# FP8 rounding done in place in the quantised-activation buffers, with the freed scratch used as a residual buffer and the residual reload schedule rearranged

A Trainium2 kernel in raw Bass, reviewed for correctness before it was run.

## The reference

~~~python
import numpy as np
import jax
import jax.numpy as jnp
def _softmax(x, axis=-1):
    return jax.nn.softmax(x, axis=axis)
def _gelu(x):
    return jax.nn.gelu(x, approximate=True)
def _silu(x):
    return jax.nn.silu(x)
def _sigmoid(x):
    return jax.nn.sigmoid(x)
def _layernorm(x, axis=-1, eps=1e-05):
    m = jnp.mean(x, axis=axis, keepdims=True)
    v = jnp.var(x, axis=axis, keepdims=True)
    return (x - m) / jnp.sqrt(v + eps)
def _scatter_add(tgt, idx, src, axis=0):
    return tgt.at[idx].add(src)
def _segment_sum(src, seg, n):
    return jax.ops.segment_sum(src, seg, n)
kernel_name = 'mk_adaln_ffn_d1_seqx_r2_b68b1d'
def setup_inputs(seed: int=0):
    np.random.seed(seed)
    _w = jnp.asarray
    def _rec_inputs():
        import jax
        import jax.numpy as jnp
        _rk = jax.random.key(seed)
        x = -0.0002928 + 1 * jax.random.normal(jax.random.fold_in(_rk, 1), (8, 1024, 512), jnp.float32)
        _lenS = 1024 - jax.random.randint(jax.random.fold_in(_rk, 7), (8,), 0, max(1, 1024 // 4) + 1, jnp.int32)
        _lenS2 = 1024 - jax.random.randint(jax.random.fold_in(_rk, 8), (8,), 0, max(1, 1024 // 4) + 1, jnp.int32)
        cond_1024 = -0.00356592 + 0.997978 * jax.random.normal(jax.random.fold_in(_rk, 11), (8, 512), jnp.float32)
        return (x, cond_1024)
    x, cond_1024 = _rec_inputs()
    def _L0_cond_setup():
        import jax, jax.numpy as jnp
        import numpy as np
        B, T, D = (128, 32, 512)
        ADA, INTER, RANK = (512, 512, 8)
        LN_EPS = 1e-05
        def _layernorm(x, g, b):
            mu = jnp.mean(x, axis=-1, keepdims=True)
            var = jnp.var(x, axis=-1, keepdims=True)
            return (x - mu) * jax.lax.rsqrt(var + LN_EPS) * g + b
        key = jax.random.key(seed)
        ks = jax.random.split(key, 9)
        return {'x': jax.random.normal(ks[0], (B, T, D), dtype=jnp.float32), 'ada_emb': jax.random.normal(ks[1], (B, ADA), dtype=jnp.float32), 'base_layer': jax.random.normal(ks[2], (D, D), dtype=jnp.float32), 'w1': jax.random.normal(ks[3], (ADA, INTER), dtype=jnp.float32) * 0.02, 'b1': jnp.zeros((INTER,), dtype=jnp.float32), 'w2': jax.random.normal(ks[4], (INTER, 2 * D * RANK), dtype=jnp.float32) * 0.02, 'b2': jnp.zeros((2 * D * RANK,), dtype=jnp.float32), 'ln_g': jnp.ones((ADA,), dtype=jnp.float32), 'ln_b': jnp.zeros((ADA,), dtype=jnp.float32)}
    _L0_cond_all = _L0_cond_setup()
    _L0_cond_in = {k: v for k, v in _L0_cond_all.items() if k in ('base_layer', 'w1', 'b1', 'w2', 'b2', 'ln_g', 'ln_b')}
    del _L0_cond_all
    def _L0_ffn_setup():
        import jax, jax.numpy as jnp
        import numpy as np
        FP8_MAX = 448.0
        def quant_fp8(x):
            amax = jnp.max(jnp.abs(x)).astype(jnp.float32)
            scale = jnp.minimum(FP8_MAX / jnp.maximum(amax, 1e-12), FP8_MAX)
            x_fp8 = jnp.clip(x * scale, -FP8_MAX, FP8_MAX).astype(jnp.float8_e4m3fn)
            return (x_fp8, 1.0 / scale)
        key = jax.random.key(seed)
        k1, k2, k3 = jax.random.split(key, 3)
        B, S, IN, OUT = (4, 4096, 512, 512)
        input = jax.random.normal(k1, (B, S, IN), dtype=jnp.float32)
        bound = 1.0 / np.sqrt(IN)
        weight = jax.random.uniform(k2, (OUT, IN), dtype=jnp.float32, minval=-bound, maxval=bound)
        bias = jax.random.uniform(k3, (OUT,), dtype=jnp.float32, minval=-bound, maxval=bound)
        return {'input': input, 'weight': weight, 'bias': bias}
    _L0_ffn_all = _L0_ffn_setup()
    _L0_ffn_in = {k: v for k, v in _L0_ffn_all.items() if k in ('weight', 'bias')}
    del _L0_ffn_all
    return {'x': x, 'cond_1024': cond_1024, 'L0_cond_base_layer': _L0_cond_in['base_layer'], 'L0_cond_w1': _L0_cond_in['w1'], 'L0_cond_b1': _L0_cond_in['b1'], 'L0_cond_w2': _L0_cond_in['w2'], 'L0_cond_b2': _L0_cond_in['b2'], 'L0_cond_ln_g': _L0_cond_in['ln_g'], 'L0_cond_ln_b': _L0_cond_in['ln_b'], 'L0_ffn_weight': _L0_ffn_in['weight'], 'L0_ffn_bias': _L0_ffn_in['bias']}
def reference(x, cond_1024, L0_cond_base_layer, L0_cond_w1, L0_cond_b1, L0_cond_w2, L0_cond_b2, L0_cond_ln_g, L0_cond_ln_b, L0_ffn_weight, L0_ffn_bias):
    import jax
    import jax.numpy as jnp
    def _L0_cond_ref(x, ada_emb, base_layer, w1, b1, w2, b2, ln_g, ln_b):
        import jax, jax.numpy as jnp
        import numpy as np
        B, T, D = (128, 32, 512)
        ADA, INTER, RANK = (512, 512, 8)
        LN_EPS = 1e-05
        def _layernorm(x, g, b):
            mu = jnp.mean(x, axis=-1, keepdims=True)
            var = jnp.var(x, axis=-1, keepdims=True)
            return (x - mu) * jax.lax.rsqrt(var + LN_EPS) * g + b
        b, t, d = x.shape
        ae = _layernorm(ada_emb, ln_g, ln_b)
        h = jax.nn.gelu(ae @ w1 + b1, approximate=False)
        xw = h @ w2 + b2
        x_a, x_b = jnp.split(xw, 2, axis=-1)
        x_a = x_a.reshape(b, d, RANK)
        x_b = x_b.reshape(b, d, RANK)
        layer = base_layer[None, :, :] + jnp.einsum('bdr,bkr->bdk', x_a, x_b)
        out = jnp.einsum('btc,bco->bto', x, layer)
        return x + out
    def _L0_ffn_ref(input, weight, bias):
        import jax, jax.numpy as jnp
        import numpy as np
        FP8_MAX = 448.0
        def quant_fp8(x):
            amax = jnp.max(jnp.abs(x)).astype(jnp.float32)
            scale = jnp.minimum(FP8_MAX / jnp.maximum(amax, 1e-12), FP8_MAX)
            x_fp8 = jnp.clip(x * scale, -FP8_MAX, FP8_MAX).astype(jnp.float8_e4m3fn)
            return (x_fp8, 1.0 / scale)
        prev_shape = input.shape
        x2d = input.reshape(-1, weight.shape[1])
        w_fp8, w_scale = quant_fp8(weight)
        x_fp8, x_scale = quant_fp8(x2d)
        acc = jnp.matmul(x_fp8.astype(jnp.float32), w_fp8.astype(jnp.float32).T)
        out2d = (acc * (x_scale * w_scale) + bias).astype(jnp.bfloat16)
        out = out2d.reshape(*prev_shape[:-1], weight.shape[0]).astype(input.dtype)
        return out
    x = x + _L0_ffn_ref(_L0_cond_ref(x, cond_1024, L0_cond_base_layer, L0_cond_w1, L0_cond_b1, L0_cond_w2, L0_cond_b2, L0_cond_ln_g, L0_cond_ln_b), L0_ffn_weight, L0_ffn_bias)
    return x
_drawn_inputs = setup_inputs
def setup_inputs(seed=0):
    import zlib
    import numpy as np
    out = dict(_drawn_inputs(seed))
    spreads = {'L0_cond_b1': (0.0, 0.1),
     'L0_cond_b2': (0.0, 0.1),
     'L0_cond_ln_g': (1.0, 0.2),
     'L0_cond_ln_b': (0.0, 0.385)}
    factors = {'L0_ffn_bias': 29.165}
    for name, (base, spread) in spreads.items():
        noise = np.random.default_rng([zlib.crc32(name.encode()), seed]).standard_normal(out[name].shape)
        drawn = base * np.exp(spread * noise) if base else spread * noise
        out[name] = jnp.asarray(drawn.astype(out[name].dtype))
    for name, factor in factors.items():
        out[name] = (out[name] * factor).astype(out[name].dtype)
    return out
~~~

## The kernel before

This version passed the check below.

~~~python
import concourse.bass as bass
from concourse import mybir
from contextlib import ExitStack
B, T, D = 8, 1024, 512
RANK = 8
P = 128
KC = D // P
N = 512
HALVES = T // N
CHUNK = KC * N
SIDES = 2
SLICES = SIDES * RANK
WHOLE = [5, 10]
SPLIT = [n for n in range(SLICES) if n not in WHOLE]
BR = B * RANK
QUAD = 32
PER_STACK = QUAD // RANK
STACKS = B // PER_STACK
LN_EPS = 1e-5
FP8_MAX = 448.0
HALF_STEP = 8.0
KEEP_MASK = -16
TO_SMALLEST_STEP = 1.5 * 2.0 ** (23 - 9)
def adaln_ffn(nc, x, cond, base, w1, b1, w2, b2, ln_g, ln_b, w, bias, out):
    f32, f32r, bf16, i16 = mybir.dt.float32, mybir.dt.float32r, mybir.dt.bfloat16, mybir.dt.int16
    ALU, ACT, AX = mybir.AluOpType, mybir.ActivationFunctionType, mybir.AxisListType
    LAST = B - 1
    ctx = ExitStack()
    with ctx:
        def sb(name, shape, dt, scope=ctx):
            return scope.enter_context(nc.sbuf_tensor(name, shape, dt))
        def sem(name):
            return ctx.enter_context(nc.semaphore(name))
        y = sb("y", [P, B, KC, T], f32)
        w_q = sb("w_q", [P, KC, D], bf16)
        ident = sb("ident", [P, P], f32)
        ones_row = sb("ones_row", [1, P], f32)
        rank_mask = sb("rank_mask", [P, B], f32)
        b1_col = sb("b1_col", [P, KC], f32)
        g_col = sb("g_col", [P, KC], f32)
        lb_col = sb("lb_col", [P, KC], f32)
        bias_col = sb("bias_col", [P, KC], f32)
        tile_max = sb("tile_max", [P, 2 * B * HALVES + 1], f32)
        part_max = sb("part_max", [P, 1], f32)
        w_part_max = sb("w_part_max", [P, 1], f32)
        w_max = sb("w_max", [P, 1], f32)
        all_max = sb("all_max", [1, 1], f32)
        sc = sb("sc", [P, 10], f32)
        w_scale, w_unscale, y_scale, unscale = (sc[:, n:n + 1] for n in (2, 3, 6, 8))
        w1_sb = y[:, LAST, 0:2, :].rearrange("p a (k n) -> p (a k) n", n=D)
        cond_sb = y[0:B, LAST, 2, 0:D]
        early = ExitStack()
        with early:
            h_spread = sb("h_spread", [P, KC, RANK, P], f32r, early)
            b2_sb = sb("b2_sb", [RANK, SIDES, D], f32, early)
            spread_b2 = sb("spread_b2", [RANK, B, RANK], f32, early)
            spread_rows = sb("spread_rows", [P, STACKS, P // QUAD, QUAD], f32, early)
            ae = sb("ae", [B, D], f32, early)
            bands = sb("bands", [P, P // QUAD, STACKS, PER_STACK], f32, early)
            h_whole = sb("h_whole", [P, KC, len(WHOLE), BR], f32, early)
            ln_stats = sb("ln_stats", [B, nc.vector.BN_STATS_DIM], f32, early)
            ln_mv = sb("ln_mv", [B, nc.vector.BN_AGGR_DIM], f32, early)
            ln_s = sb("ln_s", [B, 3], f32, early)
            ae_t = sb("ae_t", [P, KC, B], f32, early)
            h_t = sb("h_t", [P, KC, B], f32, early)
            h_hi = sb("h_hi", [P, KC, B], f32r, early)
        mid = ExitStack()
        with mid:
            layer_hi = sb("layer_hi", [P, KC, D], f32r, mid)
            layer_lo = sb("layer_lo", [P, KC, D], f32r, mid)
            layer_sum = [sb(f"layer_sum{g}", [P, KC, D // 2], f32, mid) for g in range(2)]
            products = layer_sum[0][:, :, :].rearrange("p (s a) n -> p s (a n)", s=SIDES)
            base_sb = sb("base_sb", [P, KC, D], f32, mid)
            a_stack = sb("a_stack", [P, STACKS, D], f32r, mid)
            b_stack = sb("b_stack", [P, STACKS, D], f32r, mid)
            a_own = sb("a_own", [P, D], f32r, mid)
            part_hi, part_lo = zip(*[[sb(f"part_{which}{n}", [P, KC, N], f32r, mid) for which in ("hi", "lo")]
                                     for n in range(2)])
        late = ExitStack()
        with late:
            scaled = sb("scaled", [P, 2, T], f32, late)
            ffn = [scaled[:, j // 2, T // 2 * (j % 2):T // 2 * (j % 2 + 1)].bitcast(bf16) for j in range(KC)]
            pattern = sb("pattern", [P, 2, 2 * T], i16, late)
            resid_a = sb("resid_a", [P, 3, 2, T], f32, late)
            head = sb("head", [P, N], f32, late)
            resid_b = sb("resid_b", [P, 2, 2, T], f32, late)
            y_q = [sb(f"y_q{n}", [P, KC, T], bf16, late) for n in range(2)]
        ps = ctx.enter_context(nc.psum_tensor("ps", [P, 8, N], f32))
        ps_t, ps_h = ps[:, 0, :], ps[:, 1, :]
        PRODUCT_BANK = 4
        FACTOR_BANK = (6, 2)
        ps_bcast, ps_row = ps[:, 4, 0:1], ps[0:1, 4, P:2 * P]
        cond_in = sem("cond_in")
        small_in = sem("small_in")
        w1_in = sem("w1_in")
        b2_in = sem("b2_in")
        base_in = sem("base_in")
        w_in = sem("w_in")
        w2_in = [sem(f"w2_in{n}") for n in range(4)]
        x_in = [sem(f"x_in{n}") for n in range(2)]
        x0_in = sem("x0_in")
        resid_in = [sem(f"resid_in{n}") for n in range(2)]
        consts = sem("consts")
        spread_steps = sem("spread_steps")
        own = sem("own")
        ln_var = sem("ln_var")
        ln_std = sem("ln_std")
        ae_ready = sem("ae_ready")
        ae_moved = sem("ae_moved")
        ae_t_ready = sem("ae_t_ready")
        h_sum = sem("h_sum")
        h_ready = sem("h_ready")
        spread_ready = sem("spread_ready")
        w2_hi = sem("w2_hi")
        w2_lo = sem("w2_lo")
        w2_used = sem("w2_used")
        product_kept = sem("product_kept")
        factor_mm = sem("factor_mm")
        stack_hi = sem("stack_hi")
        stack_lo = sem("stack_lo")
        spread_zero = sem("spread_zero")
        head_kept = sem("head_kept")
        base_ready = sem("base_ready")
        own_ready = sem("own_ready")
        layer_mm = sem("layer_mm")
        layer_summed = sem("layer_summed")
        layer_hi_ready = sem("layer_hi_ready")
        layer_lo_ready = sem("layer_lo_ready")
        x_hi = sem("x_hi")
        x_lo = sem("x_lo")
        y_mm = sem("y_mm")
        y_last_bank = sem("y_last_bank")
        y_kept = sem("y_kept")
        y_maxed = sem("y_maxed")
        wait_carrier = sem("wait_carrier")
        w_part_ready = sem("w_part_ready")
        w_max_ready = sem("w_max_ready")
        w_scale_ready = sem("w_scale_ready")
        w_scaled = sem("w_scaled")
        w_steps = sem("w_steps")
        w_q_ready = sem("w_q_ready")
        max_steps = sem("max_steps")
        part_max_ready = sem("part_max_ready")
        max_row = sem("max_row")
        all_max_ready = sem("all_max_ready")
        max_bcast = sem("max_bcast")
        scale_ready = sem("scale_ready")
        unscale_ready = sem("unscale_ready")
        y_scaled = sem("y_scaled")
        q_rounded = sem("q_rounded")
        q_cut = sem("q_cut")
        q_ready = sem("q_ready")
        ffn_mm = sem("ffn_mm")
        ffn_ready = sem("ffn_ready")
        added = sem("added")
        stored = sem("stored")
        def high_half(ap):
            return ap.bitcast(i16).rearrange("p k (n two) -> p k n two", two=2)[:, :, :, 1]
        def w2_slice(n):
            return y[:, n // 2, 2 * (n % 2):2 * (n % 2) + 2, :].rearrange("p a (k n) -> p (a k) n", n=N)
        def w2_half(n, j):
            return w2_slice(n)[:, 2 * j:2 * j + 2, :]
        w_stage = y[:, LAST, 0:2, :]
        w_pattern = y[:, LAST, 2:3, :].rearrange("p a n -> p (a n)").bitcast(i16).rearrange("p (k n) -> p k n", k=2)
        def resid(t, h):
            if isinstance(t, int) and t == 0:
                return y[:, LAST, 2 * h:2 * h + 2, :]
            if isinstance(t, int) and 2 * t + h < 7:
                half = 2 * t + h - 2
                return resid_a[:, half, :, :] if half < 3 else resid_b[:, half - 3, :, :]
            return y[:, t - 3, 0:2, :] if h else y[:, t - 4, 2:4, :]
        A_DONE = 9
        block = ctx.enter_context(nc.Block())
        @block.sync
        def _(sp):
            sp.dma_start(cond_sb, cond).then_inc(cond_in, 16)
            sp.dma_start(w1_sb, w1).then_inc(w1_in, 16)
            for dst, src in ((g_col[:, :], ln_g), (lb_col[:, :], ln_b),
                             (b1_col[:, :], b1), (bias_col[:, :], bias)):
                sp.dma_start(dst, src).then_inc(small_in, 16)
            sp.dma_start(b2_sb[:, :, :], b2).then_inc(b2_in, 16)
            for n in range(4):
                sp.dma_start(w2_slice(n), w2[n]).then_inc(w2_in[n], 16)
            for n in range(4, SLICES):
                sp.wait_ge(w2_in[n % 4], 16 * (n // 4))
                if n == SLICES - 2:
                    sp.wait_ge(spread_ready, 1)
                sp.dma_start(w2_slice(n), w2[n]).then_inc(w2_in[n % 4], 16)
            sp.wait_ge(w2_used, 4)
            sp.dma_start(y[:, 0, :, 0:N], x[0, :, :, 0:N]).then_inc(x_in[0], 16)
            sp.wait_ge(w2_used, 2 * WHOLE[-1] + 2)
            sp.dma_start(base_sb[:, :, :], base).then_inc(base_in, 16)
            sp.dma_start(y[:, 0, :, N:T], x[0, :, :, N:T]).then_inc(x0_in, 16)
            def load_x(b, par, before):
                sp.wait_ge(w2_used, 4 * b + 4)
                if before is not None:
                    sp.wait_ge(x_in[par], before)
                sp.dma_start(y[:, b, :, :], x[b]).then_inc(x_in[par], 16)
            load_x(1, 1, None)
            sp.wait_ge(w2_used, 2 * SLICES)
            sp.dma_start(w_stage, w).then_inc(w_in, 16)
            for b in range(2, B):
                if b == LAST:
                    sp.wait_ge(w_q_ready, 1)
                load_x(b, b % 2, 16 * (b // 2))
            sp.wait_ge(layer_hi_ready, 2 * B)
            sp.wait_ge(layer_lo_ready, 2 * B)
            def load_resid(t, h):
                sp.dma_start(resid(t, h), x[t - 1, :, 2 * h:2 * h + 2, :]).then_inc(resid_in[t % 2], 16)
            load_resid(1, 0)
            load_resid(1, 1)
            load_resid(2, 0)
            sp.wait_ge(y_mm, 4 * LAST + 2)
            load_resid(2, 1)
            sp.wait_ge(resid_in[1], 32)
            load_resid(3, 0)
            for t in range(B):
                if t + 3 < B:
                    sp.wait_ge(q_rounded, KC * (t + 1) + 2)
                    load_resid(t + 3, 1)
                if t + 4 < B:
                    sp.wait_ge(q_rounded, KC * (t + 1) + 4)
                    sp.wait_ge(resid_in[t % 2], 16 * (t + 2 + t % 2))
                    load_resid(t + 4, 0)
                size = 1 if t in (0, LAST) else 2
                for j in range(0, KC, size):
                    sp.wait_ge(added, 4 * t + j + size)
                    sp.dma_start(out[t - 1 if t else LAST, :, j:j + size, :],
                                 resid(t, j // 2)[:, j % 2:j % 2 + size, :]).then_inc(stored, 16)
            sp.wait_ge(stored, 16 * (2 * (B - 2) + 2 * KC))
        @block.gpsimd
        def _(pool):
            pool.memset(ident[:, :], 0.0).then_inc(consts, 1)
            pool.memset(ones_row[:, :], 1.0).then_inc(consts, 1)
            pool.memset(bands[:, :, :, :], 1.0).then_inc(consts, 1)
            pool.memset(spread_b2[:, :, :], 0.0).then_inc(spread_steps, 1)
            pool.memset(spread_rows[:, :, :, :], 0.0).then_inc(spread_steps, 1)
            pool.wait_ge(consts, 3)
            pool.affine_select(out=ident[:, :], in_=ident[:, :], compare_op=ALU.not_equal, fill=1.0, base=0,
                               pattern=[[-1, P]], channel_multiplier=1).then_inc(consts, 1)
            pool.memset(h_spread[:, :, :, :].bitcast(f32), 0.0).then_inc(spread_zero, 1)
            pool.memset(h_whole[:, :, :, :], 0.0).then_inc(spread_zero, 1)
            pool.affine_select(out=bands[:, :, :, :], in_=bands[:, :, :, :], compare_op=ALU.is_ge, fill=0.0,
                               base=0, pattern=[[-QUAD, P // QUAD], [0, STACKS], [-RANK, PER_STACK]],
                               channel_multiplier=1).then_inc(consts, 1)
            pool.wait_ge(consts, 5)
            pool.affine_select(out=bands[:, :, :, :], in_=bands[:, :, :, :], compare_op=ALU.is_ge, fill=0.0,
                               base=RANK - 1, pattern=[[QUAD, P // QUAD], [0, STACKS], [RANK, PER_STACK]],
                               channel_multiplier=-1).then_inc(consts, 1)
            pool.wait_ge(spread_steps, 2)
            pool.affine_select(out=spread_b2[:, :, :], in_=spread_b2[:, :, :], compare_op=ALU.not_equal, fill=1.0,
                               base=0, pattern=[[0, B], [-1, RANK]], channel_multiplier=1)\
                .then_inc(spread_steps, 1)
            for part in range(2):
                pool.wait_ge(spread_steps, 3 + part)
                pool.affine_select(out=spread_rows[:, :, :, :], in_=spread_rows[:, :, :, :],
                                   compare_op=ALU.not_equal, fill=1.0, base=-BR * part,
                                   pattern=[[-QUAD, STACKS], [0, P // QUAD], [-1, QUAD]], channel_multiplier=1)\
                    .then_inc(spread_steps, 1)
            pool.wait_ge(w_part_ready, 1)
            pool.partition_all_reduce(w_max[:, :], w_part_max[:, :], P, bass.bass_isa.ReduceOp.max)\
                .then_inc(w_max_ready, 1)
        @block.scalar
        def _(act):
            act.wait_ge(ln_var, 1)
            act.activation(ln_s[:, 1:2], ln_s[:, 0:1], ACT.Sqrt).then_inc(ln_std, 1)
            def split_w2(i):
                n = SPLIT[i]
                act.wait_ge(w2_in[n % 4], 16 * (n // 4 + 1))
                for j in range(2):
                    if i >= 2:
                        act.wait_ge(w2_used, 2 * SPLIT[i - 2] + j + 1)
                    act.activation(part_hi[i % 2][:, 2 * j:2 * j + 2, :], w2_half(n, j), ACT.Copy).then_inc(w2_hi, 1)
            for i in range(2):
                split_w2(i)
            for m in range(KC):
                act.wait_ge(h_sum, KC)
                act.activation(h_t[:, m, :], ps_h[:, B * m:B * (m + 1)], ACT.Gelu,
                               bias=b1_col[:, m:m + 1]).then_inc(h_ready, 1)
            def keep_product(s):
                act.wait_ge(w2_used, 2 * RANK * (s + 1))
                act.activation(products[:, s, :], ps[:, PRODUCT_BANK + s, :], ACT.Copy).then_inc(product_kept, 1)
            def split_x(b, h, par):
                if isinstance(b, int) and b == 0:
                    act.wait_ge(w2_used, 2 * (SLICES - 1 + h))
                else:
                    act.wait_ge(y_mm, 4 * b + 2 * h - 2)
                if isinstance(b, int) and b == 0 and h == 1:
                    act.wait_ge(x0_in, 16)
                else:
                    act.wait_ge(x_in[par], 16 * ((b + 2 - par) // 2) if isinstance(b, int) else 8 * (b - par) + 16)
                act.activation(part_hi[h][:, :, :], y[:, b, :, N * h:N * (h + 1)], ACT.Copy).then_inc(x_hi, 1)
            def keep_y(b, h, g, first_bank, waited=False):
                if not waited:
                    act.wait_ge(y_mm, 4 * b + 2 * h + g + 1)
                    if not isinstance(b, int):
                        act.sem_inc(wait_carrier, 1)
                bank = first_bank + 2 * g
                act.activation(y[:, b, 2 * g:2 * g + 2, N * h:N * (h + 1)], ps[:, bank:bank + 2, :],
                               ACT.Copy).then_inc(y_kept, 1)
            def split_layer(b, g):
                act.wait_ge(layer_summed, 2 * b + g + 1)
                if not (isinstance(b, int) and b == 0):
                    act.wait_ge(y_mm, 4 * b - 1 + g)
                act.activation(layer_hi[:, :, D // 2 * g:D // 2 * (g + 1)], layer_sum[g][:, :, :],
                               ACT.Copy).then_inc(layer_hi_ready, 1)
            def batch(b, par):
                split_x(b, 1, par)
                keep_y(b, 0, 0, 4 * par)
                split_x(b + 1, 0, 1 - par)
                keep_y(b, 0, 1, 4 * par, waited=True)
                for g in range(2):
                    split_layer(b + 1, g)
                    keep_y(b, 1, g, 4 * par, waited=True)
            for i in range(2, A_DONE):
                split_w2(i)
            keep_product(0)
            split_w2(A_DONE)
            act.wait_ge(factor_mm, STACKS)
            act.activation(a_stack[:, :, :], ps[:, FACTOR_BANK[0]:FACTOR_BANK[0] + STACKS, :], ACT.Copy)\
                .then_inc(stack_hi, 1)
            for i in range(A_DONE + 1, len(SPLIT)):
                split_w2(i)
            split_x(0, 0, 0)
            keep_product(1)
            for s in range(STACKS):
                act.wait_ge(factor_mm, STACKS + s + 1)
                act.activation(b_stack[:, s, :], ps[:, FACTOR_BANK[1] + s, :], ACT.Copy).then_inc(stack_hi, 1)
            for g in range(2):
                split_layer(0, g)
            batch(0, 0)
            act.wait_ge(w_scale_ready, 1)
            act.activation(w_stage, w_stage, ACT.Copy, scale=w_scale).then_inc(w_scaled, 1)
            with act.Fori(0, (B - 2) // 2) as i:
                batch(2 * i + 1, 1)
                batch(2 * i + 2, 0)
            split_x(LAST, 1, 1)
            act.wait_ge(y_maxed, 4 * LAST + 1)
            act.activation(head[:, :], ps[:, 4, :], ACT.Copy).then_inc(head_kept, 1)
            def scale_y(t, h):
                act.activation(y[:, t - 1, 2 * h:2 * h + 2, :], y[:, t - 1, 2 * h:2 * h + 2, :], ACT.Copy,
                               scale=y_scale).then_inc(y_scaled, 1)
            def finish_ffn(t, j):
                act.wait_ge(ffn_mm, (1, 3, 3, 4)[j] if isinstance(t, int) and t == 0 else 4 * t + j + 1)
                if not (isinstance(t, int) and t == 0):
                    act.wait_ge(added, 4 * t + j - 3)
                act.activation(ffn[j], ps[:, 2 * j:2 * j + 2, :].rearrange("p a n -> p (a n)"), ACT.Identity,
                               bias=bias_col[:, j:j + 1], scale=unscale).then_inc(ffn_ready, 1)
            def second(t, last=False):
                if isinstance(t, int) and t == 0:
                    for j in range(KC):
                        finish_ffn(t, j)
                    for h in range(2):
                        scale_y(t + 2, h)
                    return
                for h in range(2):
                    finish_ffn(t, 2 * h)
                    finish_ffn(t, 2 * h + 1)
                    if not last:
                        scale_y(t + 2, h)
            act.wait_ge(scale_ready, 1)
            act.wait_ge(head_kept, 1)
            act.wait_ge(y_kept, 4 * LAST)
            for c in range(KC):
                if c >= 2:
                    act.wait_ge(q_rounded, c - 1)
                act.activation(scaled[:, c % 2, 0:N], head[:, :] if c == 0 else ps[:, 4 + c, :], ACT.Copy,
                               scale=y_scale).then_inc(y_scaled, 1)
                act.activation(scaled[:, c % 2, N:T], ps[:, c, :], ACT.Copy, scale=y_scale).then_inc(y_scaled, 1)
            for h in range(2):
                scale_y(1, h)
            act.wait_ge(unscale_ready, 1)
            second(0)
            with act.Fori(1, B - 2) as t:
                second(t)
            second(B - 2, last=True)
            second(LAST, last=True)
        @block.vector
        def _(dve):
            count = [0]
            def then(instruction):
                count[0] += 1
                instruction.then_inc(own, 1)
                dve.wait_ge(own, count[0])
            dve.wait_ge(cond_in, 16)
            then(dve.bn_stats(out=ln_stats[:, :], in_=cond_sb))
            then(dve.bn_aggr(out=ln_mv[:, :], in_=ln_stats[:, :]))
            dve.tensor_scalar(ln_s[:, 0:1], ln_mv[:, 1:2], LN_EPS, None, ALU.add).then_inc(ln_var, 1)
            dve.wait_ge(ln_std, 1)
            then(dve.reciprocal(ln_s[:, 2:3], ln_s[:, 1:2]))
            dve.tensor_scalar(ae[:, :], cond_sb, ln_mv[:, 0:1], ln_s[:, 2:3], ALU.subtract, ALU.mult)\
                .then_inc(ae_ready, 1)
            dve.wait_ge(small_in, 16 * 4)
            for k in range(KC):
                dve.wait_ge(ae_moved, KC)
                dve.tensor_scalar(ae_t[:, k, :], ps_t[:, B * k:B * (k + 1)], g_col[:, k:k + 1], lb_col[:, k:k + 1],
                                  ALU.mult, ALU.add).then_inc(ae_t_ready, 1)
            def split_w2(i, j):
                dve.wait_ge(w2_hi, 2 * i + j + 1)
                dve.tensor_tensor(part_lo[i % 2][:, 2 * j:2 * j + 2, :], w2_half(SPLIT[i], j),
                                  part_hi[i % 2][:, 2 * j:2 * j + 2, :].bitcast(f32), ALU.subtract).then_inc(w2_lo, 1)
            split_w2(0, 0)
            split_w2(0, 1)
            split_w2(1, 0)
            dve.wait_ge(h_ready, KC)
            then(dve.tensor_copy(h_hi[:, :, :], h_t[:, :, :]))
            dve.wait_ge(spread_zero, 2)
            for r in range(RANK):
                dve.tensor_copy(h_spread[:, :, r, r:BR:RANK], h_hi[:, :, :].bitcast(f32))
                last = dve.tensor_tensor(h_spread[:, :, r, BR + r:P:RANK], h_t[:, :, :], h_hi[:, :, :].bitcast(f32),
                                         ALU.subtract)
            for i, n in enumerate(WHOLE):
                last = dve.tensor_copy(h_whole[:, :, i, n % RANK:BR:RANK], h_t[:, :, :])
            last.then_inc(spread_ready, 1)
            dve.wait_ge(consts, 6)
            dve.tensor_reduce(rank_mask[:, :], bands[:, :, :, :].rearrange("p q s n -> p (s n) q"), AX.X, ALU.add)\
                .then_inc(own, 1)
            count[0] += 1
            def stack_low(stack, s, bank, first, rows):
                at = stack[first:first + rows, s, :]
                return dve.tensor_tensor(at, ps[first:first + rows, bank, :], at.bitcast(f32), ALU.subtract)
            def own_rows(b):
                stack = a_stack[:, b // PER_STACK, :] if isinstance(b, int) else \
                    a_stack[:, bass.ds(b // PER_STACK, 1), :].rearrange("p a n -> p (a n)")
                dve.tensor_scalar(a_own[:, :], stack.bitcast(f32), rank_mask[:, b:b + 1] if isinstance(b, int)
                                  else rank_mask[:, bass.ds(b, 1)], None, ALU.mult).then_inc(own_ready, 1)
            def split_x(b, h):
                dve.wait_ge(x_hi, 2 * b + h + 1)
                dve.tensor_tensor(part_lo[h][:, :, :], y[:, b, :, N * h:N * (h + 1)],
                                  part_hi[h][:, :, :].bitcast(f32), ALU.subtract).then_inc(x_lo, 1)
            def sum_layer(b, first_bank):
                for g in range(2):
                    dve.wait_ge(layer_mm, 2 * b + g + 1)
                    if not (isinstance(b, int) and b == 0):
                        dve.wait_ge(layer_hi_ready, 2 * b + g - 1)
                    bank = first_bank + 2 * g
                    dve.tensor_tensor(layer_sum[g][:, :, :], ps[:, bank:bank + 2, :].rearrange("p a (c n) -> p (a c) n", c=2),
                                      base_sb[:, :, D // 2 * g:D // 2 * (g + 1)],
                                      ALU.add).then_inc(layer_summed, 1)
            def split_layer(b, g):
                dve.wait_ge(layer_hi_ready, 2 * b + g + 1)
                dve.tensor_tensor(layer_lo[:, :, D // 2 * g:D // 2 * (g + 1)], layer_sum[g][:, :, :],
                                  layer_hi[:, :, D // 2 * g:D // 2 * (g + 1)].bitcast(f32), ALU.subtract)\
                    .then_inc(layer_lo_ready, 1)
            def max_y(b, h, g):
                if isinstance(b, int) and b == LAST and h == 1 and g == 1:
                    for m, ready in enumerate((y_last_bank, y_mm)):
                        dve.wait_ge(ready, (1, 4 * B)[m])
                        at = 4 * B - 1 + m
                        dve.tensor_reduce(tile_max[:, at:at + 1], ps[:, 2 + m, :], AX.X, ALU.max,
                                          apply_absolute_value=True).then_inc(y_maxed, 1)
                    return
                if isinstance(b, int) and b == LAST:
                    dve.wait_ge(y_mm, 4 * b + 2 * h + g + 1)
                    bank = 4 * (1 - h) + 2 * g
                    src = ps[:, bank:bank + 2, :]
                else:
                    dve.wait_ge(y_kept, 4 * b + 2 * h + g + 1)
                    src = y[:, b, 2 * g:2 * g + 2, N * h:N * (h + 1)]
                at = 4 * b + 2 * h + g
                dve.tensor_reduce(tile_max[:, at:at + 1] if isinstance(b, int) else tile_max[:, bass.ds(at, 1)],
                                  src, AX.XY, ALU.max,
                                  apply_absolute_value=True).then_inc(y_maxed, 1)
            step = [0]
            def w_then(instruction):
                step[0] += 1
                instruction.then_inc(w_steps, 1)
                dve.wait_ge(w_steps, step[0])
            def weight_scale():
                dve.wait_ge(w_in, 16)
                dve.tensor_reduce(w_part_max[:, :], w_stage, AX.XY, ALU.max, apply_absolute_value=True)\
                    .then_inc(w_part_ready, 1)
                dve.wait_ge(w_max_ready, 1)
                w_then(dve.tensor_scalar(sc[:, 0:1], w_max[:, :], 1e-12, None, ALU.max))
                w_then(dve.reciprocal(sc[:, 1:2], sc[:, 0:1]))
                dve.tensor_scalar(w_scale, sc[:, 1:2], FP8_MAX, FP8_MAX, ALU.mult, ALU.min).then_inc(w_scale_ready, 1)
                dve.wait_ge(w_scale_ready, 1)
                dve.reciprocal(w_unscale, w_scale).then_inc(w_steps, 1)
                step[0] += 1
            def batch(b, par, last=False):
                if not last:
                    own_rows(b + 1)
                split_x(b, 1)
                if isinstance(b, int) and b == 0:
                    weight_scale()
                for g in range(2):
                    max_y(b, 0, g)
                if not last:
                    sum_layer(b + 1, 4 * (1 - par))
                    split_x(b + 1, 0)
                for g in range(2):
                    if not last:
                        split_layer(b + 1, g)
                    max_y(b, 1, g)
            split_w2(1, 1)
            for i in range(2, A_DONE + 1):
                for j in range(2):
                    split_w2(i, j)
            dve.wait_ge(stack_hi, 1)
            for q in (1, 3):
                last = stack_low(a_stack, slice(0, STACKS), slice(FACTOR_BANK[0], FACTOR_BANK[0] + STACKS), QUAD * q, QUAD)
            then(last)
            own_rows(0)
            for i in range(A_DONE + 1, len(SPLIT)):
                for j in range(2):
                    split_w2(i, j)
            dve.wait_ge(base_in, 16)
            for k in range(KC):
                last = dve.tensor_tensor(base_sb[:, k, P * k:P * (k + 1)], base_sb[:, k, P * k:P * (k + 1)],
                                         ident[:, :], ALU.add)
            last.then_inc(base_ready, 1)
            split_x(0, 0)
            for s in range(STACKS):
                dve.wait_ge(stack_hi, 1 + s + 1)
                stack_low(b_stack, s, FACTOR_BANK[1] + s, 2 * QUAD, 2 * QUAD).then_inc(stack_lo, 1)
            dve.wait_ge(base_ready, 1)
            sum_layer(0, 4)
            for g in range(2):
                split_layer(0, g)
            batch(0, 0)
            dve.wait_ge(w_scaled, 1)
            w_then(dve.tensor_scalar(w_pattern, high_half(w_stage), HALF_STEP, None, ALU.add))
            w_then(dve.tensor_scalar(w_pattern, w_pattern, KEEP_MASK, None, ALU.bitwise_and))
            dve.tensor_scalar(w_q[:, :, :].rearrange("p (a k) n -> p a (k n)", a=2), w_pattern.bitcast(bf16),
                              TO_SMALLEST_STEP, TO_SMALLEST_STEP, ALU.add, ALU.subtract).then_inc(w_q_ready, 1)
            with dve.Fori(0, (B - 2) // 2) as i:
                batch(2 * i + 1, 1)
                batch(2 * i + 2, 0)
            batch(LAST, LAST % 2, last=True)
            dve.wait_ge(y_maxed, 4 * B + 1)
            dve.tensor_reduce(part_max[:, :], tile_max[:, :], AX.X, ALU.max).then_inc(part_max_ready, 1)
            dve.wait_ge(max_row, 1)
            dve.tensor_reduce(all_max[:, :], ps_row, AX.X, ALU.max).then_inc(all_max_ready, 1)
            dve.wait_ge(max_bcast, 1)
            dve.tensor_scalar(sc[:, 4:5], ps_bcast, 1e-12, None, ALU.max).then_inc(max_steps, 1)
            dve.wait_ge(max_steps, 1)
            dve.reciprocal(sc[:, 5:6], sc[:, 4:5]).then_inc(max_steps, 1)
            dve.wait_ge(max_steps, 2)
            dve.tensor_scalar(y_scale, sc[:, 5:6], FP8_MAX, FP8_MAX, ALU.mult, ALU.min).then_inc(scale_ready, 1)
            dve.wait_ge(scale_ready, 1)
            dve.reciprocal(sc[:, 7:8], y_scale).then_inc(max_steps, 1)
            dve.wait_ge(max_steps, 3)
            dve.tensor_scalar(unscale, sc[:, 7:8], w_unscale, None, ALU.mult).then_inc(unscale_ready, 1)
            def round_up(t, h):
                dve.wait_ge(q_ready, KC * t - KC + 2 * h + 2)
                dve.wait_ge(y_scaled, 2 * KC + 2 * (t - 1) + h + 1)
                dve.tensor_scalar(pattern[:, h, :].rearrange("p (k n) -> p k n", k=2),
                                  high_half(y[:, t - 1, 2 * h:2 * h + 2, :]), HALF_STEP, None,
                                  ALU.add).then_inc(q_rounded, 2)
            def cut(t, h):
                dve.wait_ge(q_rounded, KC * t + 2 * h + 2)
                dve.tensor_scalar(pattern[:, h, :], pattern[:, h, :], KEEP_MASK, None, ALU.bitwise_and)\
                    .then_inc(q_cut, 2)
            def small_steps(t, h, par):
                dve.wait_ge(q_cut, KC * t + 2 * h + 2)
                if h == 0 and not (isinstance(t, int) and t < 2):
                    dve.wait_ge(ffn_mm, 4 * t - 4)
                dve.tensor_scalar(y_q[par][:, 2 * h:2 * h + 2, :].rearrange("p k n -> p (k n)"),
                                  pattern[:, h, :].bitcast(bf16), TO_SMALLEST_STEP, TO_SMALLEST_STEP,
                                  ALU.add, ALU.subtract).then_inc(q_ready, 2)
            def add_x(t, j, par):
                if j == 0 and not (isinstance(t, int) and t == 0):
                    dve.wait_ge(resid_in[par], 16 * (t + par))
                dve.wait_ge(ffn_ready, 4 * t + j + 1)
                at = resid(t, j // 2)[:, j % 2, :]
                dve.tensor_tensor(at, at, ffn[j], ALU.add).then_inc(added, 1)
            def second(t, par, last=False):
                if not last:
                    for step_of in (round_up, cut):
                        for h in range(2):
                            step_of(t + 1, h)
                    if isinstance(t, int) and t == 0:
                        for j in range(2):
                            add_x(t, j, par)
                    for h in range(2):
                        small_steps(t + 1, h, 1 - par)
                for j in range(2 if isinstance(t, int) and t == 0 else 0, KC):
                    add_x(t, j, par)
            def piece(c):
                return pattern[:, c // 2, T * (c % 2):T * (c % 2 + 1)]
            def round_up_chunk(c):
                dve.wait_ge(y_scaled, 2 * c + 2)
                dve.tensor_scalar(piece(c).rearrange("p (a n) -> p a n", a=1),
                                  high_half(scaled[:, c % 2:c % 2 + 1, :]), HALF_STEP, None, ALU.add)\
                    .then_inc(q_rounded, 1)
            def cut_chunk(c):
                dve.wait_ge(q_rounded, c + 1)
                dve.tensor_scalar(piece(c), piece(c), KEEP_MASK, None, ALU.bitwise_and).then_inc(q_cut, 1)
            def small_steps_chunk(c):
                dve.wait_ge(q_cut, c + 1)
                dve.tensor_scalar(y_q[0][:, c, :], piece(c).bitcast(bf16), TO_SMALLEST_STEP, TO_SMALLEST_STEP,
                                  ALU.add, ALU.subtract).then_inc(q_ready, 1)
            round_up_chunk(0)
            cut_chunk(0)
            for c in range(1, KC):
                round_up_chunk(c)
                small_steps_chunk(c - 1)
                cut_chunk(c)
            small_steps_chunk(KC - 1)
            second(0, 0)
            second(1, 1)
            second(2, 0)
            second(3, 1)
            with dve.Fori(0, (B - 6) // 2) as i:
                second(2 * i + 4, 0)
                second(2 * i + 5, 1)
            second(6, 0)
            second(LAST, LAST % 2, last=True)
        @block.tensor
        def _(pe):
            pe.wait_ge(consts, 6)
            pe.wait_ge(ae_ready, 1)
            for k in range(KC):
                pe.matmul(ps_t[:, B * k:B * (k + 1)], ae[:, P * k:P * (k + 1)], ident[0:B, 0:B],
                          start=True, stop=True).then_inc(ae_moved, 1)
            pe.wait_ge(w1_in, 16)
            pe.wait_ge(ae_t_ready, KC)
            for m in range(KC):
                for k in range(KC):
                    last = pe.matmul(ps_h[:, B * m:B * (m + 1)], y[:, LAST, k // 2, D * (k % 2) + P * m:D * (k % 2) + P * (m + 1)], ae_t[:, k, :],
                                     start=(k == 0), stop=(k == KC - 1))
                last.then_inc(h_sum, 1)
            def finish_factors(side):
                pe.wait_ge(product_kept, side + 1)
                for s in range(STACKS):
                    pe.matmul(ps[:, FACTOR_BANK[side] + s, :], spread_rows[:, s, :, :].rearrange("p a n -> p (a n)"),
                              products[:, side, :], start=True, stop=True).then_inc(factor_mm, 1)
            pe.wait_ge(spread_ready, 1)
            for n in range(SLICES):
                side, r = n // RANK, n % RANK
                if n in WHOLE:
                    pe.wait_ge(w2_in[n % 4], 16 * (n // 4 + 1))
                for j in range(2):
                    if n in WHOLE:
                        for k in range(2 * j, 2 * j + 2):
                            last = pe.matmul(ps[0:BR, PRODUCT_BANK + side, :], h_whole[:, k, WHOLE.index(n), :],
                                             w2_slice(n)[:, k, :], start=False, stop=False)
                    else:
                        i = SPLIT.index(n)
                        pe.wait_ge(w2_lo, 2 * i + j + 1)
                        for k in range(2 * j, 2 * j + 2):
                            for part in (part_hi, part_lo):
                                last = pe.matmul(ps[:, PRODUCT_BANK + side, :], h_spread[:, k, r, :],
                                                 part[i % 2][:, k, :],
                                                 start=(r == 0 and k == 0 and part is part_hi),
                                                 stop=(r == RANK - 1 and k == KC - 1 and part is part_lo))
                    last.then_inc(w2_used, 1)
                if r == 1:
                    pe.wait_ge(b2_in, 16)
                    pe.wait_ge(spread_steps, 5)
                    pe.matmul(ps[0:BR, PRODUCT_BANK + side, :], spread_b2[:, :, :].rearrange("p a n -> p (a n)"),
                              b2_sb[:, side, :], start=False, stop=False)
                if n == SPLIT[A_DONE - 1]:
                    finish_factors(0)
            finish_factors(1)
            def layer(b, first_bank):
                stack = b_stack[:, b // PER_STACK, :] if isinstance(b, int) else \
                    b_stack[:, bass.ds(b // PER_STACK, 1), :].rearrange("p a n -> p (a n)")
                pe.wait_ge(own_ready, b + 1)
                for g in range(2):
                    if not (isinstance(b, int) and b < 2):
                        pe.wait_ge(y_kept, 4 * b - 5 + g)
                    cols = slice(D // 2 * g, D // 2 * (g + 1))
                    for c in range(KC):
                        at = ps[:, first_bank + 2 * g + c // 2, D // 2 * (c % 2):D // 2 * (c % 2 + 1)]
                        last = pe.matmul(at, a_own[:, P * c:P * (c + 1)], stack[:, cols], start=True, stop=True)
                    last.then_inc(layer_mm, 1)
            def x_layer(b, h, first_bank, last_tile=False):
                pe.wait_ge(x_lo, 2 * b + h + 1)
                for g in range(2):
                    if h == 0:
                        pe.wait_ge(layer_lo_ready, 2 * b + g + 1)
                    else:
                        pe.wait_ge(y_kept, 4 * b - 2 + g + 1 if last_tile else 4 * b + g + 1)
                    for m in range(2):
                        c = 2 * g + m
                        for k in range(KC):
                            w_hi = layer_hi[:, k, P * c:P * (c + 1)]
                            w_lo = layer_lo[:, k, P * c:P * (c + 1)]
                            for w_part, x_part in ((w_hi, part_hi), (w_hi, part_lo), (w_lo, part_hi)):
                                last = pe.matmul(ps[:, first_bank + c, :], w_part, x_part[h][:, k, :],
                                                 start=(k == 0 and w_part is w_hi and x_part is part_hi),
                                                 stop=(k == KC - 1 and w_part is w_lo))
                        if last_tile and g == 1 and m == 0:
                            last.then_inc(y_last_bank, 1)
                    last.then_inc(y_mm, 1)
            def batch(b, par, last=False):
                x_layer(b, 0, 4 * par)
                if not last:
                    layer(b + 1, 4 * (1 - par))
                x_layer(b, 1, 4 * (1 - par if last else par), last_tile=last)
            pe.wait_ge(stack_lo, 1)
            layer(0, 4)
            pe.wait_ge(stack_lo, STACKS)
            batch(0, 0)
            with pe.Fori(0, (B - 2) // 2) as i:
                batch(2 * i + 1, 1)
                batch(2 * i + 2, 0)
            batch(LAST, LAST % 2, last=True)
            pe.wait_ge(part_max_ready, 1)
            pe.wait_ge(head_kept, 1)
            pe.matmul(ps_row, part_max[:, :], ident[:, :], start=True, stop=True).then_inc(max_row, 1)
            pe.wait_ge(all_max_ready, 1)
            pe.matmul(ps_bcast, ones_row[:, :], all_max[:, :], start=True, stop=True).then_inc(max_bcast, 1)
            def add_chunk(par, j, k):
                for h in range(HALVES):
                    last = pe.matmul(ps[:, 2 * j + h, :], w_q[:, k, P * j:P * (j + 1)],
                                     y_q[par][:, k, N * h:N * (h + 1)], start=(k == 0), stop=(k == KC - 1))
                if k == KC - 1:
                    last.then_inc(ffn_mm, 1)
            def second(t, par):
                pe.wait_ge(q_ready, KC * t + KC)
                for j in range(KC):
                    pe.wait_ge(ffn_ready, 4 * t + j - 3)
                    for k in range(KC):
                        add_chunk(par, j, k)
            pe.wait_ge(w_q_ready, 1)
            pe.wait_ge(y_scaled, 4)
            for k in range(KC):
                pe.wait_ge(q_ready, k + 1)
                for j in (0, 2):
                    add_chunk(0, j, k)
            pe.wait_ge(y_scaled, 2 * KC)
            for j in (1, 3):
                for k in range(KC):
                    add_chunk(0, j, k)
            with pe.Fori(0, (B - 2) // 2) as i:
                second(2 * i + 1, 1)
                second(2 * i + 2, 0)
            second(LAST, LAST % 2)
def kernel(x, cond_1024, L0_cond_base_layer, L0_cond_w1, L0_cond_b1, L0_cond_w2, L0_cond_b2, L0_cond_ln_g,
           L0_cond_ln_b, L0_ffn_weight, L0_ffn_bias):
    import numpy as np
    import concourse.bacc as bacc
    from concourse.bass_utils import run_bass_kernel_spmd
    def rows(a):
        a = np.asarray(a)
        return a.reshape(KC, P, -1).transpose(1, 0, 2)
    def column(a):
        return np.asarray(a).reshape(KC, P).T
    w2 = np.asarray(L0_cond_w2)
    b2 = np.asarray(L0_cond_b2)
    arrays = {
        "x": np.asarray(x).reshape(B, T, KC, P).transpose(0, 3, 2, 1),
        "cond": np.asarray(cond_1024),
        "base": rows(L0_cond_base_layer),
        "w1": rows(L0_cond_w1),
        "b1": column(L0_cond_b1),
        "w2": w2.reshape(KC, P, SIDES, D, RANK).transpose(2, 4, 1, 0, 3).reshape(SLICES, P, KC, D),
        "b2": b2.reshape(SIDES, D, RANK).transpose(2, 0, 1),
        "ln_g": column(L0_cond_ln_g),
        "ln_b": column(L0_cond_ln_b),
        "w": rows(np.asarray(L0_ffn_weight).T),
        "bias": column(L0_ffn_bias),
    }
    arrays = {f"in_{k}": np.ascontiguousarray(v) for k, v in arrays.items()}
    nc = bacc.Bacc("TRN2", target_bir_lowering=False, num_devices=1)
    args = [nc.dram_tensor(k, v.shape, mybir.dt.from_np(v.dtype), kind="ExternalInput").ap()
            for k, v in arrays.items()]
    out = nc.dram_tensor("out", (B, P, KC, T), mybir.dt.float32, kind="ExternalOutput").ap()
    adaln_ffn(nc, *args, out)
    got = run_bass_kernel_spmd(nc, [arrays], core_ids=[0]).results[0]["out"]
    return np.ascontiguousarray(got.transpose(0, 3, 2, 1).reshape(B, T, D))
~~~

## The change

The three rounding steps (add half a step, mask the low bits, add and subtract the smallest-step constant) now run in place inside `y_q`, so the separate `pattern` scratch is no longer needed. Its 8 KiB per partition becomes `resid_c`, which holds the second half of residual tile 3. All residuals of tiles 1 to 3 can therefore be prefetched. Each later tile `t` reuses both halves of `y[:, t - 4]` as soon as those halves have been rounded.

~~~diff
--- before.py
+++ after.py
@@ -79,9 +79,9 @@
         late = ExitStack()
         with late:
             scaled = sb("scaled", [P, 2, T], f32, late)
             ffn = [scaled[:, j // 2, T // 2 * (j % 2):T // 2 * (j % 2 + 1)].bitcast(bf16) for j in range(KC)]
-            pattern = sb("pattern", [P, 2, 2 * T], i16, late)
+            resid_c = sb("resid_c", [P, 1, 2, T], f32, late)
             resid_a = sb("resid_a", [P, 3, 2, T], f32, late)
             head = sb("head", [P, N], f32, late)
             resid_b = sb("resid_b", [P, 2, 2, T], f32, late)
             y_q = [sb(f"y_q{n}", [P, KC, T], bf16, late) for n in range(2)]
@@ -164,12 +164,13 @@
         w_pattern = y[:, LAST, 2:3, :].rearrange("p a n -> p (a n)").bitcast(i16).rearrange("p (k n) -> p k n", k=2)
         def resid(t, h):
             if isinstance(t, int) and t == 0:
                 return y[:, LAST, 2 * h:2 * h + 2, :]
-            if isinstance(t, int) and 2 * t + h < 7:
+            if isinstance(t, int) and t < 4:
                 half = 2 * t + h - 2
-                return resid_a[:, half, :, :] if half < 3 else resid_b[:, half - 3, :, :]
-            return y[:, t - 3, 0:2, :] if h else y[:, t - 4, 2:4, :]
+                return resid_a[:, half, :, :] if half < 3 else resid_b[:, half - 3, :, :] if half < 5 \
+                    else resid_c[:, 0, :, :]
+            return y[:, t - 4, 2 * h:2 * h + 2, :]
         A_DONE = 9
         block = ctx.enter_context(nc.Block())
         @block.sync
         def _(sp):
@@ -213,16 +214,17 @@
             sp.wait_ge(y_mm, 4 * LAST + 2)
             load_resid(2, 1)
             sp.wait_ge(resid_in[1], 32)
             load_resid(3, 0)
+            sp.wait_ge(y_mm, 4 * B)
+            load_resid(3, 1)
             for t in range(B):
-                if t + 3 < B:
-                    sp.wait_ge(q_rounded, KC * (t + 1) + 2)
-                    load_resid(t + 3, 1)
                 if t + 4 < B:
-                    sp.wait_ge(q_rounded, KC * (t + 1) + 4)
-                    sp.wait_ge(resid_in[t % 2], 16 * (t + 2 + t % 2))
-                    load_resid(t + 4, 0)
+                    if t:
+                        sp.wait_ge(resid_in[t % 2], 16 * (t + 2 + t % 2))
+                    for h in range(2):
+                        sp.wait_ge(q_rounded, KC * (t + 1) + 2 * h + 2)
+                        load_resid(t + 4, h)
                 size = 1 if t in (0, LAST) else 2
                 for j in range(0, KC, size):
                     sp.wait_ge(added, 4 * t + j + size)
                     sp.dma_start(out[t - 1 if t else LAST, :, j:j + size, :],
@@ -540,24 +542,23 @@
             dve.wait_ge(scale_ready, 1)
             dve.reciprocal(sc[:, 7:8], y_scale).then_inc(max_steps, 1)
             dve.wait_ge(max_steps, 3)
             dve.tensor_scalar(unscale, sc[:, 7:8], w_unscale, None, ALU.mult).then_inc(unscale_ready, 1)
-            def round_up(t, h):
-                dve.wait_ge(q_ready, KC * t - KC + 2 * h + 2)
+            def q_half(par, h):
+                return y_q[par][:, 2 * h:2 * h + 2, :]
+            def round_up(t, h, par):
+                if not (isinstance(t, int) and t < 2):
+                    dve.wait_ge(ffn_mm, 4 * t - 4)
                 dve.wait_ge(y_scaled, 2 * KC + 2 * (t - 1) + h + 1)
-                dve.tensor_scalar(pattern[:, h, :].rearrange("p (k n) -> p k n", k=2),
-                                  high_half(y[:, t - 1, 2 * h:2 * h + 2, :]), HALF_STEP, None,
-                                  ALU.add).then_inc(q_rounded, 2)
-            def cut(t, h):
+                dve.tensor_scalar(q_half(par, h).bitcast(i16), high_half(y[:, t - 1, 2 * h:2 * h + 2, :]), HALF_STEP,
+                                  None, ALU.add).then_inc(q_rounded, 2)
+            def cut(t, h, par):
                 dve.wait_ge(q_rounded, KC * t + 2 * h + 2)
-                dve.tensor_scalar(pattern[:, h, :], pattern[:, h, :], KEEP_MASK, None, ALU.bitwise_and)\
-                    .then_inc(q_cut, 2)
+                dve.tensor_scalar(q_half(par, h).bitcast(i16), q_half(par, h).bitcast(i16), KEEP_MASK, None,
+                                  ALU.bitwise_and).then_inc(q_cut, 2)
             def small_steps(t, h, par):
                 dve.wait_ge(q_cut, KC * t + 2 * h + 2)
-                if h == 0 and not (isinstance(t, int) and t < 2):
-                    dve.wait_ge(ffn_mm, 4 * t - 4)
-                dve.tensor_scalar(y_q[par][:, 2 * h:2 * h + 2, :].rearrange("p k n -> p (k n)"),
-                                  pattern[:, h, :].bitcast(bf16), TO_SMALLEST_STEP, TO_SMALLEST_STEP,
+                dve.tensor_scalar(q_half(par, h), q_half(par, h), TO_SMALLEST_STEP, TO_SMALLEST_STEP,
                                   ALU.add, ALU.subtract).then_inc(q_ready, 2)
             def add_x(t, j, par):
                 if j == 0 and not (isinstance(t, int) and t == 0):
                     dve.wait_ge(resid_in[par], 16 * (t + par))
@@ -567,29 +568,27 @@
             def second(t, par, last=False):
                 if not last:
                     for step_of in (round_up, cut):
                         for h in range(2):
-                            step_of(t + 1, h)
+                            step_of(t + 1, h, 1 - par)
                     if isinstance(t, int) and t == 0:
                         for j in range(2):
                             add_x(t, j, par)
                     for h in range(2):
                         small_steps(t + 1, h, 1 - par)
                 for j in range(2 if isinstance(t, int) and t == 0 else 0, KC):
                     add_x(t, j, par)
-            def piece(c):
-                return pattern[:, c // 2, T * (c % 2):T * (c % 2 + 1)]
             def round_up_chunk(c):
                 dve.wait_ge(y_scaled, 2 * c + 2)
-                dve.tensor_scalar(piece(c).rearrange("p (a n) -> p a n", a=1),
-                                  high_half(scaled[:, c % 2:c % 2 + 1, :]), HALF_STEP, None, ALU.add)\
-                    .then_inc(q_rounded, 1)
+                dve.tensor_scalar(y_q[0][:, c:c + 1, :].bitcast(i16), high_half(scaled[:, c % 2:c % 2 + 1, :]),
+                                  HALF_STEP, None, ALU.add).then_inc(q_rounded, 1)
             def cut_chunk(c):
                 dve.wait_ge(q_rounded, c + 1)
-                dve.tensor_scalar(piece(c), piece(c), KEEP_MASK, None, ALU.bitwise_and).then_inc(q_cut, 1)
+                dve.tensor_scalar(y_q[0][:, c, :].bitcast(i16), y_q[0][:, c, :].bitcast(i16), KEEP_MASK, None,
+                                  ALU.bitwise_and).then_inc(q_cut, 1)
             def small_steps_chunk(c):
                 dve.wait_ge(q_cut, c + 1)
-                dve.tensor_scalar(y_q[0][:, c, :], piece(c).bitcast(bf16), TO_SMALLEST_STEP, TO_SMALLEST_STEP,
+                dve.tensor_scalar(y_q[0][:, c, :], y_q[0][:, c, :], TO_SMALLEST_STEP, TO_SMALLEST_STEP,
                                   ALU.add, ALU.subtract).then_inc(q_ready, 1)
             round_up_chunk(0)
             cut_chunk(0)
             for c in range(1, KC):
@@ -603,9 +602,9 @@
             second(3, 1)
             with dve.Fori(0, (B - 6) // 2) as i:
                 second(2 * i + 4, 0)
                 second(2 * i + 5, 1)
-            second(6, 0)
+            second(B - 2, 0)
             second(LAST, LAST % 2, last=True)
         @block.tensor
         def _(pe):
             pe.wait_ge(consts, 6)
~~~

## The check

The check is the build for the chip, then a run in the instruction-level simulator with its race detector on. The run must end, and the outputs must be finite and agree with the reference within bounds. The ways it can end:

A. it passes
B. a data race: two accesses to the same memory (SBUF, PSUM or DRAM) that nothing orders, a PSUM bank conflict among them
C. a semaphore race: a wait that different increments can meet, or an increment or clear that is not ordered with a wait and can change what the wait sees
D. deadlock or hang: instructions wait on each other for ever, whether the build finds the cycle, the simulator stops, or the run times out
E. NaN or inf turns up in an output or on the way
F. wrong values: finite, but they differ from the reference by more than the check allows
G. a read of memory that was never written or still holds another tile's data, or an access out of bounds
H. the build refuses the kernel: no space, an operand or instruction that the hardware rules do not allow, or a check of the builder such as low-precision accumulation
I. the chip stops the program with an error

## The review, before the run

**Overlays.** `resid_c` takes the size and place of `pattern`, 8–16 KiB into the overlay, which is `layer_lo` in the `mid` scope. `load_resid(3, 1)` is issued after `sp.wait_ge(layer_lo_ready, 2 * B)` and `sp.wait_ge(y_mm, 4 * B)`. DVE's writes and PE's reads of `layer_lo` are then over. Safe.

`y_q[0]` and `y_q[1]` lie over `part_hi[1]` and `part_lo[1]`. DVE now writes them earlier, from `round_up_chunk` and `round_up`. It has already waited for `y_mm` at `4 * B` in the last `max_y`. Safe.

**In-place `y_q` against PE.** Tile t overwrites the buffer of tile t-2, whose matmuls bring `ffn_mm` to 4(t-1). `round_up` waits for `4 * t - 4`, which is the same number, and tiles 0 and 1 need no wait.

This cannot deadlock. Before `round_up(t + 1)`, DVE has passed `add_x(t - 1, 3)`. That needs `ffn_ready` 4t, and so `ffn_mm` 4t.

The chain inside one half is ordered by `q_rounded`, then `q_cut`, then `q_ready`. The counts are 4 after the chunks and then 2 per half, giving 6, 8, 10, which match `KC * t + 2 * h + 2`. The old `q_ready` wait protected `pattern` and is no longer needed.

**Shapes and numerics.** `q_half(par, h).bitcast(i16)` is [128, 2, 1024], the same as `high_half(...)`. The chunk form is [128, 1, 1024] on both sides. Input and output coincide exactly, and the arithmetic and dtypes are those of the old version. Safe.

**Reuse of `y`.** `load_resid(t + 4, h)` overwrites `y[:, t, 2h:2h+2]`. Its last reader is `round_up(t + 1, h)`, which brings `q_rounded` to `KC * (t + 1) + 2 * h + 2`, exactly the wait. ACT's in-place scaling is ordered before that through `y_scaled`. The last form of `resid`, in `y[:, t - 4]`, serves only t = 4 to 7. Safe.

**`resid_in`, the least trusted place.** DVE waits once per tile for `16 * (t + par)`.
- `resid_in[1]`: tiles 1, 3, 5, 7 bring it to 32, 64, 96, 128. SP waits for 32 before `load_resid(3, 0)`, for 64 before tile 5 (t = 1) and for 96 before tile 7 (t = 3). Each threshold has one set of increments that can meet it.
- `resid_in[0]`: tiles 2, 4, 6 bring it to 32, 64, 96. SP waits for 64 before tile 6 (t = 2). Before tile 4 (t = 0), the wait for 32 is now skipped by `if t:`. The old code performed it: `16 * (t + 2 + t % 2)` is 32 at t = 0.

Other waits might supply the missing order. SP's remaining waits before issuing tile 4 are `resid_in[1]` at 32, `y_mm` at 32 and `q_rounded` at 6 and 8. None follows the completion of `load_resid(2, 0)` or `load_resid(2, 1)`. DVE first waits on `resid_in[0]` in `add_x(2, 0, 0)`, long after `round_up(1, h)` has released SP. ACT and PE never wait on it.

Four DMAs, worth 64 in all, can therefore be outstanding on `resid_in[0]` while DVE waits for 32. A mixture of tile 2's and tile 4's increments could meet that wait with part of tile 2's data absent. Sharing SP's queue does not help. The Trainium skill's page "DMA: Bandwidth & Descriptors" says completion is not FIFO per issuing engine, and that two DMAs in flight on one semaphore can satisfy an earlier wait falsely.

The rest of the kernel keeps this rule. `w2_in` and `x_in` are each waited on before the next load with the same semaphore, and `resid_in[1]` before the next tile's loads, although the `w2` slices share no destination. Semaphores such as `small_in` and `stored`, with several DMAs in flight, are waited on only at their full total.

In the simulated timing, tile 2 very likely lands first, so the values would be right. A detector that works from ordering should still reject the wait at 32.

Chances: A 15%, B 6%, C 74%, D 1%, E 0.5%, F 1.5%, G 1%, H 1%, I 0%.

Forecast: C

## The result

The version failed with a semaphore race.

~~~text
SemaphoreRace: DVE (I-1062) waits for semaphore $113 resid_in0 >= 32, which can be met by SP (I-120) (incremented it to 16), SP (I-122) (incremented it to 32) and also by SP (I-120) (incremented it to 16), SP (I-122) (incremented it to 32), SP (I-128) (incremented it to 48), SP (I-130) (incremented it to 64), SP (I-152) (incremented it to 96): on hardware the wait may pass after either.
~~~

## The repair

A later version passed the same check. Against the failing version:

~~~diff
--- before.py
+++ after.py
@@ -219,8 +219,7 @@
             load_resid(3, 1)
             for t in range(B):
                 if t + 4 < B:
-                    if t:
-                        sp.wait_ge(resid_in[t % 2], 16 * (t + 2 + t % 2))
+                    sp.wait_ge(resid_in[t % 2], 16 * (t + 2 + t % 2))
                     for h in range(2):
                         sp.wait_ge(q_rounded, KC * (t + 1) + 2 * h + 2)
                         load_resid(t + 4, h)
~~~

## Why

**The fault.** The change rewrote SP's residual loop so that the wait before a reload is skipped on the first trip:

`if t:`
`sp.wait_ge(resid_in[t % 2], 16 * (t + 2 + t % 2))`

At t = 0 the old code waited here for `resid_in[0]` >= 16 * (0 + 2 + 0) = 32 before it issued `load_resid(4, 0)`. Tiles 2, 4 and 6 all count on `resid_in[0]`, two DMAs of 16 each, so 32 is the full count of tile 2.

Without that wait, SP issues tile 4's loads after `resid_in[1]` at 32, `y_mm` at 4 * B = 32, and `q_rounded` at 6 and 8. None of these follows the completion of `load_resid(2, 0)` or `load_resid(2, 1)`.

**The wait that is hurt.** In `add_x`, DVE waits for `16 * (t + par)` on `resid_in[par]`. With par = 0 this gives 32 only at t = 2, so the waiter I-1062 is the wait in `add_x(2, 0, 0)`. DVE runs `round_up(1, h)`, which releases tile 4's loads, in `second(0, 0)`. That is well before `add_x(2, 0, 0)`. Up to four DMAs worth 64 can thus be in flight on one semaphore against a wait for 32.

**The instruction numbers.** Counting one number per wait and one per DMA on SP from I-120 as `load_resid(2, 0)`, I-122 is `load_resid(2, 1)`. I-128 and I-130 are tile 4's two halves. After the four stores of t = 0 and all of t = 1, I-152 is `load_resid(6, 1)`. The totals 16, 32, 48, 64 and 96 agree with this.

Tile 6 can appear because its gates, `q_rounded` at 14 and 16, are met by `round_up(3, h)`. In `second(2, 0)` that runs before `add_x(2, 0, 0)`. SP's wait for 64 still stands before tile 6, and only all four earlier DMAs can supply 64. The hole is therefore between tiles 2 and 4.

**The damage.** `add_x` adds in place into `resid_a[:, 2]` and `resid_b[:, 0]`. If part of the 32 came from tile 4, DVE could add onto bytes that had not arrived, and the late DMA could then overwrite the sum.

**The repair.** It deletes `if t:` and makes the wait unconditional. For t = 1, 2 and 3 nothing changes, because the condition was already true. At t = 0 SP now holds tile 4's loads until the semaphore has reached 32, when only tile 2's DMAs have been issued on it. From then on 32 can mean only that tile 2 has landed. This is a cure, since it restores the order of the transfers themselves.

The repair leaves the in-place rounding in `y_q`, `resid_c`, the early `load_resid(3, 1)` and the new `resid` mapping as they were, and that version passes. They were not the cause.

**Not settled.** No output values of the failing version are shown, so whether it computed correctly in the simulator is unknown. The message does not say why `load_resid(6, 0)`, I-150 by this count, is absent from its list.

## On a chip

It could do harm on a chip: the wait may pass before tile 2's residual has landed, so the output for that tile could be computed from stale bytes or have its sum overwritten. The Trainium skill's page "DMA: Bandwidth & Descriptors" says that DMAs from one issuing engine need not complete in order, and it reports stale data seen on trn2 when two DMAs in flight shared a semaphore. No run of this kernel on a chip is shown.

## The review in hindsight

The review was right in both letter and cause. The deciding step was to list SP's waits for each tile on `resid_in[0]`, evaluate the skipped expression at t = 0 as 32, and then ask whether another wait supplied the order: "None follows the completion of `load_resid(2, 0)` or `load_resid(2, 1)`." It then named the waiter as `add_x(2, 0, 0)`, the only place with a wait for 32 on that semaphore.

One detail went unmentioned. Its count of four DMAs worth 64 outstanding together is right, since SP waits for 64 before tile 6, but the tool's list reaches 96. Tile 6's loads can also be issued before DVE's wait, since `round_up(3, h)` precedes `add_x(2, 0, 0)` in `second(2, 0)`. This does not alter the cause, because SP's wait for 64 still separates tile 6 from the earlier four.

## What to carry to other kernels

When a prefetch schedule is rearranged, list every DMA on each semaphore in issue order and every wait with its evaluated threshold, the first trip included. Before a later DMA is issued on the same semaphore, the issuing engine must be ordered after the earlier ones have completed, or the waiter must wait for the total of everything in flight. A wait that guards no shared buffer can still be what gives a threshold its meaning, and issue order on one queue does not replace it.
